# A change to a kernel

A Trainium2 kernel in raw Bass. Each change is traced through the code before it is run; then its result is given, and at the end why.

## The kernel

This version passes the check below. Parts that the changes do not touch are left out, as marked.

~~~python
from contextlib import ExitStack
import concourse.bass as bass
from concourse import mybir
F32 = mybir.dt.float32
F32R = mybir.dt.float32r
BF16 = mybir.dt.bfloat16
U32 = mybir.dt.uint32
I32 = mybir.dt.int32
ALU = mybir.AluOpType
ACT = mybir.ActivationFunctionType
AX = mybir.AxisListType
P = 128
EPS = 1e-5
ROUTER_TEMP = 1.5
MASKED = -1e30
PAIRS = 8
TOP = 2
BLOCKS = 2
ROWS = BLOCKS * P
WBUFS = 4
YBUFS = 4
FIN = 4
NO_TOKEN = 1e6
def postln_block(nc, x, wq, wk, wv, bq, bk, bv, wo, bo, gamma, beta, router_wt, w1, w2, out):
    SEQS, S, D = x.shape
    TILES = S // P
    HD = wq.shape[1]
    HEADS = 2 * PAIRS
    DH = HD // HEADS
    E = router_wt.shape[1]
    HID = w1.shape[1] // E
    CH = HID // P
    assert (S, D, DH, E, CH, TILES) == (256, P, 64, PAIRS, 4, 2)
    QUADS = PAIRS // 2
    LAST = SEQS * QUADS
    SCALE = DH ** -0.5
    TOKENS = SEQS * S
    CAP = TOKENS + ROWS
    TAIL = ROWS + 3 * S
    LINE = D + 5
    TOK, SLOT, GATE, MORE, KEEP = D, D + 1, D + 2, D + 3, D + 4
    NJ = (TOP * TOKENS + E * (ROWS - 1)) // ROWS
    COUNTED = SEQS - 3
    NJ1 = -(-(TOP * COUNTED * S - E * (ROWS - 1)) // ROWS)
    STEPS_PER_EXPERT = -(-TOKENS // ROWS)
    FINS = TOKENS // P // FIN
    queue = nc.dram_tensor("queue", (E * CAP + ROWS, LINE), F32, kind="Internal").ap()
    y_tok = nc.dram_tensor("y_tok", (TOP * TOKENS, D), F32, kind="Internal").ap()
    with ExitStack() as ctx:
        def sb(name, shape, dt=F32):
            return ctx.enter_context(nc.sbuf_tensor(name, shape, dt))
        def psum(name, shape):
            return ctx.enter_context(nc.psum_tensor(name, shape, F32))
        def sem(name):
            return ctx.enter_context(nc.semaphore(name))
        f_y = sb("f_y", [P, FINS, TOP, FIN * D])
        early_use = f_y[:].rearrange("p f k d -> p (f k d)")
        wqkv_raw = early_use[:, 0:3 * HD].rearrange("p (i c) -> p i c", i=3)
        ot = early_use[:, 3 * HD:3 * HD + 2 * PAIRS * S].rearrange("p (a c t) -> p a c t", a=2, c=PAIRS)
        v = early_use[:, 7 * HD:7 * HD + TILES * HD].rearrange("p (k c) -> p k c", k=TILES)
        wqkv_hi = sb("wqkv_hi", [P, 3, HD], F32R)
        wqkv_lo = sb("wqkv_lo", [P, 3, HD], F32R)
# ... lines 63 to 138 left out
        t_past = sb("t_past", [P, NJ1, E])
        t_expert = sb("t_expert", [P, NJ])
# ... lines 141 to 165 left out
        ps_s = psum("ps_s", [P, 2, 2, 512])
        ps_a = psum("ps_a", [P, 2, 512])
        ps_b = psum("ps_b", [P, 512])
        ps_f = psum("ps_f", [P, 512])
        x_loaded = [sem("x_loaded_even"), sem("x_loaded_odd")]
        attn_w_loaded = [sem("attn_w_loaded_first"), sem("attn_w_loaded_second")]
        small_loaded = sem("small_loaded")
        wo_loaded = sem("wo_loaded")
        spare_zeroed = sem("spare_zeroed")
# ... lines 175 to 178 left out
        attn_w_hi = sem("attn_w_hi")
        attn_w_lo = sem("attn_w_lo")
# ... lines 181 to 195 left out
        pt_first_done = sem("pt_first_done")
        v_done = sem("v_done")
        xt_hi_done = sem("xt_hi_done")
        xnt_done = sem("xnt_done")
# ... lines 200 to 203 left out
        probs_done = sem("probs_done")
        res_done = sem("res_done")
        xt_lo_done = sem("xt_lo_done")
# ... lines 207 to 257 left out
        def expert_out(j, i):
            return (ps_b if j % 2 == 0 else ps_a[:, 1])[:, i * P:(i + 1) * P]
        def logits_at(n):
            if n < SEQS:
                return ps_s[:, 1, 0, 384:384 + TILES * E]
            return ps_a[:, 1, 0:TILES * E] if n == SEQS else ps_f[:, 256:256 + TILES * E]
        def ranks_at(n):
            return ps_s[:, 1, 0, 384:384 + (TILES + 1) * E] if n < SEQS else ps_f[:, 384:384 + (TILES + 1) * E]
        def projection_at(n, i):
            return ps_f[:, 0:D] if n < SEQS else ps_f[:, i * D:(i + 1) * D]
        def sequences(step):
            for n in range(SEQS):
                for q in range(QUADS):
                    step(n, q, n * QUADS + q)
        MID = range(1, SEQS)
        LATE = range(2, SEQS)
        @block.sync
        def _(sp):
            for n in range(2):
                sp.dma_start(x_raw[:, n], x[n].rearrange("(i p) d -> p i d", p=P)).then_inc(x_loaded[n], 16)
            for half in range(2):
                cols = slice(half * 512, (half + 1) * 512)
                for i, w in enumerate((wq, wk, wv)):
                    sp.dma_start(wqkv_raw[:, i, cols], w[:, cols]).then_inc(attn_w_loaded[half], 16)
            sp.dma_start(wo_sb[:], wo.rearrange("p (c d) -> p c d", c=PAIRS)).then_inc(wo_loaded, 16)
            sp.wait_ge(consts_ready, 1)
            sp.dma_start(queue[E * CAP:E * CAP + ROWS].rearrange("(i p) d -> p i d", p=P),
                         empty[:, 0:BLOCKS]).then_inc(spare_zeroed, 16)
            def step(n, q, d):
                if q == 0 and 1 <= n < SEQS - 1:
                    sp.wait_ge(xt_ready, n)
                    sp.wait_ge(xb_done, n)
                    sp.dma_start(x_raw[:, (n + 1) % 2], x[n + 1].rearrange("(i p) d -> p i d", p=P)
                                 ).then_inc(x_loaded[(n + 1) % 2], 16)
                if q == 3 and n == SEQS - 2:
                    sp.wait_ge(tail_done, 1)
                    for e in range(E):
                        tail = sp.value_load(t_tail[0:1, e:e + 1], min_val=0, max_val=E * CAP - TAIL)
                        sp.dma_start(queue[bass.ds(tail, TAIL), :].rearrange("(p i) d -> p (i d)", p=P),
                                     empty[:].rearrange("p i d -> p (i d)")).then_inc(tails_zeroed, 16)
            sequences(step)
            def load_weights(j):
                buf = j % WBUFS
                if j >= WBUFS:
                    sp.wait_ge(m_rows_ready, j - WBUFS + 1)
                col = sp.value_load(tab_w[0:1, j:j + 1], min_val=0, max_val=(E - 1) * HID)
                sp.dma_start(m_w1[:, buf, :], w1[:, bass.ds(col, HID)]).then_inc(m_w_loaded[buf], 16)
                sp.dma_start(m_w2[:, buf, :], w2[:, bass.ds(col, HID)]).then_inc(m_w_loaded[buf], 16)
# ... lines 306 to 342 left out
        def _(pool):
# ... lines 344 to 381 left out
            LINKS = 8
# ... lines 383 to 420 left out
            def residual_input(n):
                pool.wait_ge(bo_done, 1)
                if n >= 1:
                    pool.wait_ge(res_done, n * TILES)
                pool.wait_ge(x_loaded[n % 2], (n // 2 + 1) * 16)
                for i in range(TILES):
                    ins = pool.tensor_tensor(xb[:, i, :], x_raw[:, n % 2, i, :], bo_sb[:], ALU.add)
                ins.then_inc(xb_done, 1)
            def step(n, q, d):
                if q == 3 and n in MID:
                    norm(n)
                if q == 3 and n < SEQS:
                    residual_input(n)
                if q == 3 and n in LATE:
                    send_tokens(n)
# ... lines 436 to 458 left out
        def _(act):
# ... lines 460 to 462 left out
            def evacuate_qk(d, pair):
                c = d % QUADS * 2 + pair
                act.wait_ge(qk_ready, d * 2 + pair + 1)
                act.activation(qk[:, pair, 0, :], ps_a[:, pair, 0:S], ACT.Identity, bias=bq_sb[:, c:c + 1])
                act.activation(qk[:, pair, 1, :], ps_a[:, pair, S:2 * S], ACT.Identity, bias=bk_sb[:, c:c + 1]
                               ).then_inc(qk_done, 1)
            def evacuate_second_v(count, half):
                act.wait_ge(v_ready, count)
                act.activation(v[:, 1, half * 512:(half + 1) * 512], ps_f[:], ACT.Copy).then_inc(v_done, 1)
            def exponentials(d, pair, h):
                row = probs[:, d % 2, pair, h, :]
                act.wait_ge(max_done, d * 4 + pair * 2 + h + 1)
                act.activation(row[:, 0:2 * P], row[:, 0:2 * P], ACT.Exp, scale=-1.0,
                               bias=neg_max[:, pair, h, 0:1], accum_out=sums[:, d % 2, pair, h, 0:1])
                act.activation(row[:, 2 * P:3 * P], row[:, 2 * P:3 * P], ACT.Exp, scale=-1.0,
                               bias=neg_max[:, pair, h, 1:2], accum_out=sums[:, d % 2, pair, h, 1:2]
                               ).then_inc(exp_done, 1)
            act.wait_ge(xt_ready, 1)
            act.activation(xt_hi[:, 0, :], ps_f[:, 0:S], ACT.Copy).then_inc(xt_hi_done, 1)
            act.wait_ge(small_loaded, 16 * 7)
            act.wait_ge(biases_ready, 1)
            evacuate_qk(0, 0)
            evacuate_qk(0, 1)
            def router_exponentials(n):
                act.wait_ge(r_diff_done, n - 1)
                act.activation(r_exp[:], r_diff[:], ACT.Exp, scale=1.0 / ROUTER_TEMP).then_inc(r_exp_done, 1)
            def copy_outputs(d):
                par, first = (d - 2) // QUADS % 2, (d - 2) % QUADS * 2
                act.wait_ge(o_ready, d - 1)
                act.activation(ot[:, par, first:first + 2, :].rearrange("p c t -> p (c t)"), ps_b[:], ACT.Copy
                               ).then_inc(ot_done, 1)
            def first_pt(d):
                act.wait_ge(pt_first_ready, d)
                act.activation(pt[:, 0], ps_s[:, 0, :, 0:3 * P], ACT.Copy).then_inc(pt_first_done, 1)
            def step(n, q, d):
                if q == 1 and n in LATE:
                    router_exponentials(n)
                if d < LAST:
                    for h in range(2):
                        exponentials(d, 0, h)
                if 2 <= d < LAST + 2:
                    copy_outputs(d)
                if q == 2 and n + 1 < SEQS:
                    act.wait_ge(xt_ready, n + 2)
                    act.activation(xt_hi[:, (n + 1) % 2, :], ps_f[:, 0:S], ACT.Copy).then_inc(xt_hi_done, 1)
                if d < LAST:
                    for h in range(2):
                        exponentials(d, 1, h)
                if d + 1 < LAST:
                    evacuate_qk(d + 1, 0)
                if q == 3 and n in MID:
                    act.wait_ge(zt_ready, n)
                if 1 <= d <= LAST:
                    first_pt(d)
                if q == 3 and n in MID:
                    act.activation(xnt[:].rearrange("p (i t) -> p i t", i=TILES), ps_s[:, 0, :, 3 * P:4 * P],
                                   ACT.Identity, scale=gamma_sb[:, 0:1], bias=beta_sb[:, 0:1]).then_inc(xnt_done, 1)
                if d + 1 < LAST:
                    evacuate_qk(d + 1, 1)
                if q == 0 and n < SEQS:
                    evacuate_second_v(n * 4 + 2, 0)
                if q == 3 and n < SEQS:
                    evacuate_second_v(n * 4 + 4, 1)
            sequences(step)
            def affine(j):
                act.wait_ge(m_xt_ready, j + 1)
                act.activation(m_xnt[:, j % 2, :], ps_a[:, 0, 0:ROWS], ACT.Identity, scale=gamma_sb[:, 0:1],
                               bias=beta_sb[:, 0:1]).then_inc(m_xnt_done, 1)
# ... lines 531 to 535 left out
            for j in range(NJ):
                for c in range(CH):
                    act.wait_ge(m_z_ready, j * CH + c + 1)
                    if j >= 1:
                        act.wait_ge(m_h_done, (j - 1) * CH + c + 1)
                    act.activation(m_tanh[:, c, :], ps_s[:, c // 2, c % 2, 0:ROWS], ACT.Tanh, scale=0.5
                                   ).then_inc(m_tanh_done, 1)
                if j + 1 < NJ:
                    affine(j + 1)
                if j == 2:
                    act.wait_ge(zt_ready, SEQS)
                    act.activation(xnt[:], ps_f[:, 0:S], ACT.Identity, scale=gamma_sb[:, 0:1],
                                   bias=beta_sb[:, 0:1]).then_inc(xnt_done, 1)
                if j == 4:
                    router_exponentials(SEQS + 1)
# ... lines 551 to 556 left out
                ins.then_inc(f_out_done, 1)
        @block.vector
        def _(dve):
            def split_attn_weights(half):
                cols = slice(half * 512, (half + 1) * 512)
                dve.wait_ge(attn_w_loaded[half], 16 * 3)
                dve.tensor_scalar(wqkv_hi[:, 0, cols], wqkv_raw[:, 0, cols], SCALE, None, ALU.mult)
                dve.tensor_copy(wqkv_hi[:, 1:3, cols], wqkv_raw[:, 1:3, cols]).then_inc(attn_w_hi, 1)
                dve.wait_ge(attn_w_hi, half + 1)
                dve.scalar_tensor_tensor(out=wqkv_lo[:, 0, cols], in0=wqkv_raw[:, 0, cols], scalar=SCALE,
                                         in1=wqkv_hi[:, 0, cols].bitcast(F32), op0=ALU.mult,
                                         op1=ALU.subtract)
                dve.tensor_tensor(wqkv_lo[:, 1:3, cols], wqkv_raw[:, 1:3, cols],
                                  wqkv_hi[:, 1:3, cols].bitcast(F32), ALU.subtract).then_inc(attn_w_lo, 1)
            def rest_of_xt(count, par):
                dve.wait_ge(xt_hi_done, count)
                dve.tensor_tensor(xt_lo[:, par, :], ps_f[:, 0:S], xt_hi[:, par, :].bitcast(F32), ALU.subtract
                                  ).then_inc(xt_lo_done, 1)
            split_attn_weights(0)
            rest_of_xt(1, 0)
            dve.wait_ge(small_loaded, 16 * 7)
            dve.tensor_scalar(bq_sb[:], bq_raw[:], SCALE, None, ALU.mult).then_inc(biases_ready, 1)
            dve.tensor_copy(bv_wide[:], bv_sb[:].unsqueeze(2).to_broadcast([P, PAIRS, P])).then_inc(bv_wide_done, 1)
            links = 0
            def link(ins):
                nonlocal links
                ins.then_inc(t_link, 1)
                links += 1
                dve.wait_ge(t_link, links)
            def cumulate(steps):
                link(dve.tensor_tensor(t_cumpart[:], steps.unsqueeze(1).to_broadcast([P, E, E]), upto[:], ALU.mult))
                link(dve.tensor_reduce(t_cum[:], t_cumpart[:], AX.X, ALU.add))
            def find_experts(first, last):
                n = last - first
                link(dve.tensor_tensor(t_past[:, 0:n], t_cum[:].unsqueeze(1).to_broadcast([P, n, E]),
                                       step_no[:, 0:n].unsqueeze(2).to_broadcast([P, n, E]), ALU.is_le))
                link(dve.tensor_reduce(t_expert[:, first:last], t_past[:, 0:n], AX.X, ALU.add))
            def find_offsets(first, last):
                n = last - first
                link(dve.tensor_tensor(t_part[:, 0:n], t_past[:, 0:n], t_jump[:].unsqueeze(1).to_broadcast([P, n, E]),
                                       ALU.mult))
                link(dve.tensor_reduce(t_offset[:, first:last], t_part[:, 0:n], AX.X, ALU.add))
            def first_table(part):
                if part == 0:
                    link(dve.tensor_tensor(t_used[:], t_count[:].unsqueeze(2).to_broadcast([P, E, STEPS_PER_EXPERT]),
                                           step_rows[:].unsqueeze(1).to_broadcast([P, E, STEPS_PER_EXPERT]), ALU.is_ge))
                    link(dve.tensor_reduce(t_steps[:], t_used[:], AX.X, ALU.add))
                    cumulate(t_steps[:])
                if part == 1:
                    link(dve.tensor_scalar(t_jump[:], t_steps[:], -float(ROWS), float(CAP), ALU.mult, ALU.add))
                    find_experts(0, NJ1)
                if part == 2:
                    find_offsets(0, NJ1)
                    link(dve.scalar_tensor_tensor(out=t_row[:, 0:NJ1], in0=step_no[:, 0:NJ1], scalar=float(ROWS),
                                                  in1=t_offset[:, 0:NJ1], op0=ALU.mult, op1=ALU.add))
                if part == 3:
                    dve.tensor_scalar(tab_w[:, 0:NJ1], t_expert[0:1, 0:NJ1], float(E - 1), float(HID), ALU.min, ALU.mult)
                    dve.tensor_scalar(tab_x[:, 0:NJ1], t_row[0:1, 0:NJ1], float(E * CAP), None, ALU.min
                                      ).then_inc(first_table_done, 1)
            def second_table(part):
# ... lines 617 to 628 left out
                if part == 3:
                    link(dve.tensor_tensor(t_skip[:], t_steps[:], t_taken[:, 1:E + 1], ALU.subtract))
                    link(dve.tensor_scalar(t_jump[:], t_skip[:], -float(ROWS), float(CAP), ALU.mult, ALU.add))
                    find_experts(NJ1, NJ)
                if part == 4:
                    find_offsets(NJ1, NJ)
                    link(dve.tensor_scalar(t_line[:, NJ1:NJ], step_no[:, 0:NJ - NJ1], t_taken[:, 0:1], float(ROWS),
# ... lines 636 to 642 left out
            def masked_maximum(d, pair, h):
                row = probs[:, d % 2, pair, h, :]
                dve.tensor_tensor_reduce(out=row[:, 0:2 * P], in0=ps_s[:, pair, h, 0:2 * P],
                                         in1=mask[:].rearrange("p a b -> p (a b)"), scale=-1.0,
                                         scalar=-MASKED, op0=ALU.add, op1=ALU.min,
                                         accum_out=neg_max[:, pair, h, 0:1])
                dve.tensor_tensor_reduce(out=row[:, 2 * P:3 * P], in0=ps_s[:, pair, h, 2 * P:3 * P],
                                         in1=mask[:, 1, :], scale=-1.0, scalar=-MASKED, op0=ALU.add,
                                         op1=ALU.min, accum_out=neg_max[:, pair, h, 1:2]).then_inc(max_done, 1)
            def normalise(d, pair):
                dve.wait_ge(exp_done, d * 4 + pair * 2 + 2)
                dve.reciprocal(inv_sums[:, d % 2, pair], sums[:, d % 2, pair]).then_inc(inv_done, 1)
                dve.wait_ge(inv_done, d * 2 + pair + 1)
                for h in range(2):
                    row = probs[:, d % 2, pair, h, :]
                    dve.tensor_scalar(row[:, 0:2 * P], row[:, 0:2 * P], inv_sums[:, d % 2, pair, h, 0:1], None, ALU.mult)
                    ins = dve.tensor_scalar(row[:, 2 * P:3 * P], row[:, 2 * P:3 * P],
                                            inv_sums[:, d % 2, pair, h, 1:2], None, ALU.mult)
                ins.then_inc(probs_done, 1)
            def evacuate_first_v(count, half):
                dve.wait_ge(v_ready, count)
                dve.tensor_copy(v[:, 0, half * 512:(half + 1) * 512], ps_f[:]).then_inc(v_done, 1)
# ... lines 665 to 691 left out
            def variance(n, q):
                if q == 2:
                    dve.wait_ge(res_done, n * TILES - 1)
                    dve.bn_stats(stats[:, 0, :], res[:, 0, :])
                if q == 3:
                    dve.wait_ge(res_done, n * TILES)
                    dve.bn_stats(stats[:, 1, :], res[:, 1, :]).then_inc(stats_done, 1)
                    dve.wait_ge(stats_done, n)
                    if n >= 2:
                        dve.wait_ge(z_done, n - 1)
                    for i in range(TILES):
                        ins = dve.bn_aggr(mv[:, i, :], stats[:, i, :])
                    ins.then_inc(mv_done, 1)
            def slots(n, q):
                if q == 3:
# ... lines 707 to 711 left out
                    dve.wait_ge(slot_part_done, n - 1)
                    dve.tensor_reduce(slot_f[:], slot_part[:], AX.X, ALU.add).then_inc(slot_f_done, 1)
                    dve.wait_ge(slot_f_done, n - 1)
                    if n >= 4:
# ... lines 716 to 722 left out
                                      ).then_inc(slots_done, 1)
                    if n == SEQS - 2:
                        dve.tensor_copy(t_tail[:], next_slot[0:1, (n + 1) % 2, :]).then_inc(tail_done, 1)
                        link(dve.scalar_tensor_tensor(out=t_count[:], in0=next_slot[:, (n + 1) % 2, :], scalar=-float(ROWS),
                                                      in1=expert_base[:], op0=ALU.add, op1=ALU.subtract))
            def router_difference(n):
                dve.wait_ge(logits_ready, n - 1)
                logits = logits_at(n).rearrange("p (i e) -> p i e", i=TILES)
                dve.tensor_reduce(r_negmax[:], logits, AX.X, ALU.max, negate=True).then_inc(r_negmax_done, 1)
                dve.wait_ge(r_negmax_done, n - 1)
                dve.tensor_tensor(r_diff[:], logits, r_negmax[:].unsqueeze(2).to_broadcast([P, TILES, E]),
                                  ALU.add).then_inc(r_diff_done, 1)
            def places(n):
                dve.wait_ge(ranks_ready, n - 1)
                if n >= 3:
                    dve.wait_ge(ranks_done, n - 2)
                dve.tensor_tensor(slot_if[:], ranks_at(n)[:, 0:TILES * E].rearrange("p (i e) -> p i e", i=TILES),
                                  next_slot[:, n % 2, :].unsqueeze(1).to_broadcast([P, TILES, E]), ALU.add)
                dve.tensor_tensor(next_slot[:, (n + 1) % 2, :], ranks_at(n)[:, TILES * E:(TILES + 1) * E],
                                  next_slot[:, n % 2, :], ALU.add).then_inc(ranks_done, 1)
            def second_pt(d):
                dve.wait_ge(pt_second_ready, d)
                dve.tensor_copy(pt[:, 1], ps_s[:, 1, :, 0:3 * P]).then_inc(pt_second_done, 1)
            def residual(n, i):
                dve.wait_ge(proj_ready, (n - 1) * TILES + (i + 1 if n < SEQS else TILES))
                if i == 0:
                    dve.wait_ge(xb_done, n)
                    if n >= 2:
                        dve.wait_ge(z_done, n - 1)
                dve.tensor_tensor(res[:, i, :], projection_at(n, i), xb[:, i, :], ALU.add).then_inc(res_done, 1)
            def step(n, q, d):
                if n in MID:
                    variance(n, q)
                if n == SEQS - 1 and q == 3:
                    first_table(3)
                if d < LAST:
                    dve.wait_ge(scores_ready, d * 2 + 1)
                    masked_maximum(d, 0, 0)
                    masked_maximum(d, 0, 1)
                    dve.wait_ge(scores_ready, d * 2 + 2)
                    masked_maximum(d, 1, 0)
                    masked_maximum(d, 1, 1)
                    normalise(d, 0)
                if n in LATE:
                    router(n, q)
                    slots(n, q)
                if n == 0 and q == 1:
                    dve.wait_ge(bo_ready, 1)
                    dve.tensor_tensor(bo_sb[:], ps_f[:, 0:D], bo_sb[:], ALU.add).then_inc(bo_done, 1)
                if q == 2 and n + 1 < SEQS:
                    rest_of_xt(n + 2, (n + 1) % 2)
                if q == 0 and n < SEQS:
                    evacuate_first_v(n * 4 + 1, 0)
                if q == 3 and n < SEQS:
                    evacuate_first_v(n * 4 + 3, 1)
                if d < LAST:
                    normalise(d, 1)
                if d >= 1:
                    second_pt(d)
                if n == SEQS - 1 and q < 3:
                    first_table(q)
                if q == 0 and n in LATE:
                    router_difference(n)
                if q == 2 and n in LATE:
                    places(n)
                if q in (1, 2) and n in MID:
                    residual(n, q - 1)
                if d == 0:
                    split_attn_weights(1)
            sequences(step)
            def destinations(j):
                dve.wait_ge(m_x_loaded[j % WBUFS], (j // WBUFS + 1) * 16)
                line = m_x[:, j % WBUFS]
                dve.scalar_tensor_tensor(out=m_second[:, j % 2, :], in0=line[:, :, SLOT], scalar=t_row[:, j:j + 1],
                                         in1=row_no[:], op0=ALU.subtract, op1=ALU.is_equal
                                         ).then_inc(m_second_done, 1)
                dve.wait_ge(m_second_done, j + 1)
                if j >= 2 * YBUFS:
                    dve.wait_ge(m_y_sent[j % YBUFS], (j // YBUFS - 1) * BLOCKS * 16)
                dve.scalar_tensor_tensor(out=m_dest[:, j % (2 * YBUFS), :], in0=m_second[:, j % 2, :], scalar=float(TOKENS),
                                         in1=line[:, :, TOK], op0=ALU.mult, op1=ALU.add).then_inc(m_dest_done, 1)
                if j >= 2:
                    dve.wait_ge(m_keep_done, j - 1)
                dve.scalar_tensor_tensor(out=m_scale[:, j % 2, :], in0=m_second[:, j % 2, :], scalar=1.0,
                                         in1=line[:, :, KEEP], op0=ALU.subtract, op1=ALU.mult
                                         ).then_inc(m_scale_done, 1)
                dve.tensor_tensor(m_extra[:, j % 2, :], m_second[:, j % 2, :], line[:, :, MORE], ALU.mult
                                  ).then_inc(m_extra_done, 1)
                dve.wait_ge(m_extra_done, j + 1)
                dve.tensor_tensor(m_gate[:, j % 4, :], m_extra[:, j % 2, :], line[:, :, GATE], ALU.add
                                  ).then_inc(m_gate_done, 1)
            def keep(j):
                dve.wait_ge(m_scale_done, j + 1)
                if j >= 3:
                    dve.wait_ge(m_rows_done, j - 2)
                for i in range(BLOCKS):
                    ins = dve.tensor_scalar(m_keep[:, j % 3, i, :], m_x[:, j % WBUFS, i, 0:D],
                                            m_scale[:, j % 2, i:i + 1], None, ALU.mult)
                ins.then_inc(m_keep_done, 1)
# ... lines 822 to 887 left out
        def _(pe):
            def product(dst, terms):
                for i, (lhs, rhs) in enumerate(terms):
                    ins = pe.matmul(dst, lhs, rhs, start=(i == 0), stop=(i == len(terms) - 1))
                return ins
            def split_terms(hi, lo, rhs_hi, rhs_lo):
                return [(hi, rhs_hi), (hi, rhs_lo), (lo, rhs_hi)]
            def qk_projection(par, c, pair):
                cols = slice(c * P, (c + 1) * P)
                for i in range(2):
                    ins = product(ps_a[:, pair, i * S:(i + 1) * S],
                                  split_terms(wqkv_hi[:, i, cols], wqkv_lo[:, i, cols],
                                              xt_hi[:, par, :], xt_lo[:, par, :]))
                ins.then_inc(qk_ready, 1)
            def v_projection(par, half, tile):
                toks, cols = slice(tile * P, (tile + 1) * P), slice(half * 512, (half + 1) * 512)
                product(ps_f[:], split_terms(xt_hi[:, par, toks], xt_lo[:, par, toks], wqkv_hi[:, 2, cols],
                                             wqkv_lo[:, 2, cols])).then_inc(v_ready, 1)
# ... lines 906 to 914 left out
            def attention_output(c, pair):
                for k, dst, src in ((0, slice(0, 2 * P), slice(0, 2 * P)), (1, slice(P, 2 * P), slice(2 * P, 3 * P))):
                    for h in range(2):
                        r = slice(h * DH, (h + 1) * DH)
                        cols = slice(pair * S + dst.start, pair * S + dst.stop)
                        ins = pe.matmul(ps_b[r, cols], v[:, k, c * P + h * DH:c * P + (h + 1) * DH], pt[:, pair, h, src],
                                        start=(k == 0), stop=(k == 1), skip_group_check=True)
                return ins
            def transpose_probs(buf, pair):
                for h in range(2):
                    for dst, src in ((0, 2 * P), (P, 0), (2 * P, P)):
                        ins = pe.transpose(ps_s[:, pair, h, dst:dst + P], probs[:, buf, pair, h, src:src + P], ident[:])
                return ins
            def router_logits(n):
                for i in range(TILES):
                    ins = pe.matmul(logits_at(n)[:, i * E:(i + 1) * E], xnt[:, i * P:(i + 1) * P],
                                    rw_sb[:], start=True, stop=True)
                ins.then_inc(logits_ready, 1)
# ... lines 933 to 940 left out
            def output_projection(n, i):
                par = (n - 1) % 2
                product(projection_at(n, i), [(ot[:, par, c, i * P:(i + 1) * P], wo_sb[:, c, :]) for c in range(PAIRS)]
                        ).then_inc(proj_ready, 1)
            def transpose_input(n):
                for i in range(TILES):
                    ins = pe.transpose(ps_f[:, i * P:(i + 1) * P], x_raw[:, n % 2, i, :], ident[:])
                ins.then_inc(xt_ready, 1)
            def first_filler(n, q):
                if q == 0 and n < SEQS:
                    if n == 0:
                        pe.wait_ge(xt_lo_done, 1)
                    else:
                        pe.wait_ge(v_done, n * 4)
                    v_projection(n % 2, 0, 0)
                if q == 1 and n == 0:
                    pe.wait_ge(v_done, 2)
                    pe.wait_ge(wo_loaded, 16)
                    pe.wait_ge(bv_wide_done, 1)
                    product(ps_f[:, 0:D], [(bv_wide[:, c, :], wo_sb[:, c, :]) for c in range(PAIRS)]).then_inc(bo_ready, 1)
                if q == 2 and n + 1 < SEQS:
                    if n == 0:
                        pe.wait_ge(bo_done, 1)
                    else:
                        pe.wait_ge(res_done, n * TILES - 1)
                    pe.wait_ge(x_loaded[(n + 1) % 2], ((n + 1) // 2 + 1) * 16)
                    transpose_input(n + 1)
                if q == 3 and n < SEQS:
                    if n == 0:
                        pe.wait_ge(xt_lo_done, 2)
                    else:
                        pe.wait_ge(res_done, n * TILES)
                    v_projection(n % 2, 1, 0)
            def second_filler(n, q):
                if q == 0 and n < SEQS:
                    pe.wait_ge(v_done, n * 4 + 1)
                    v_projection(n % 2, 0, 1)
                if q == 1 and n in MID:
                    pe.wait_ge(v_done, min(n * 4 + 2, SEQS * 4))
                    pe.wait_ge(ot_done, n * QUADS)
                    output_projection(n, 0)
                if q == 2 and n in MID:
                    if n + 1 < SEQS:
                        pe.wait_ge(xt_lo_done, n + 2)
                    else:
                        pe.wait_ge(res_done, n * TILES - 1)
                    output_projection(n, 1)
                if q == 3 and n < SEQS:
                    pe.wait_ge(v_done, n * 4 + 3)
                    v_projection(n % 2, 1, 1)
            def step(n, q, d):
                if d < LAST:
                    for pair in range(2):
                        pe.wait_ge(qk_done, d * 2 + pair + 1)
                        if d >= 2:
                            pe.wait_ge((pt_first_done, pt_second_done)[pair], d - 1)
                        if pair == 0 and q == 0 and n >= 2:
                            pe.wait_ge(xnt_done, n - 1)
                        if pair == 1 and q == 1 and n in LATE:
                            pe.wait_ge(r_diff_done, n - 1)
                        if pair == 1 and q == 3 and n in LATE:
                            pe.wait_ge(ranks_done, n - 1)
                        scores(pair)
                if 2 <= d < LAST + 2:
                    pe.wait_ge(pt_first_done, d - 1)
                    pe.wait_ge(pt_second_done, d - 1)
                    if q == 2:
                        pe.wait_ge(v_done, n * 4 + 2)
                    if q == 0:
                        pe.wait_ge(v_done, n * 4)
                    if d >= 3:
                        pe.wait_ge(ot_done, d - 2)
                    for pair in range(2):
                        ins = attention_output((d - 2) % QUADS * 2 + pair, pair)
                    ins.then_inc(o_ready, 1)
                first_filler(n, q)
                if d + 1 < LAST:
                    if q == 3:
                        pe.wait_ge(xt_lo_done, n + 2)
                    if d == 1:
                        pe.wait_ge(attn_w_lo, 2)
                    for pair in range(2):
                        qk_projection((d + 1) // QUADS % 2, (d + 1) % QUADS * 2 + pair, pair)
                if 1 <= d <= LAST:
                    pe.wait_ge(probs_done, d * 2 - 1)
                    pe.wait_ge(max_done, min(d * 4 + 2, LAST * 4))
                    transpose_probs((d - 1) % 2, 0).then_inc(pt_first_ready, 1)
                if q == 3 and n in MID:
                    pe.wait_ge(z_done, n)
                    for i in range(TILES):
                        ins = pe.transpose(ps_s[:, 0, i, 3 * P:4 * P], z[:, (n - 1) % 2, i, 0:D], ident[:])
                    ins.then_inc(zt_ready, 1)
                if 1 <= d <= LAST:
                    pe.wait_ge(max_done, min(d * 4 + 4, LAST * 4))
                if q == 0 and n in LATE:
                    pe.wait_ge(xnt_done, n - 1)
                    router_logits(n)
                if q == 2 and n in LATE:
                    pe.wait_ge(r_diff_done, n - 1)
                    pe.wait_ge(chosen_any_done, n - 1)
                    ranks(n)
                if 1 <= d <= LAST:
                    pe.wait_ge(probs_done, d * 2)
                    transpose_probs((d - 1) % 2, 1).then_inc(pt_second_ready, 1)
                second_filler(n, q)
            pe.wait_ge(consts_ready, 1)
            pe.wait_ge(x_loaded[0], 16)
            transpose_input(0)
            pe.wait_ge(attn_w_lo, 1)
            pe.wait_ge(xt_lo_done, 1)
            qk_projection(0, 0, 0)
            qk_projection(0, 1, 1)
            sequences(step)
            def transpose_x(j):
                pe.wait_ge(m_x_loaded[j % WBUFS], (j // WBUFS + 1) * 16)
                if j >= 1:
                    pe.wait_ge(m_xnt_done, j)
                for i in range(BLOCKS):
                    ins = pe.transpose(ps_a[:, 0, i * P:(i + 1) * P], m_x[:, j % WBUFS, i, 0:D], ident[:])
                ins.then_inc(m_xt_ready, 1)
            def hidden(j):
                pe.wait_ge(m_w_loaded[j % WBUFS], (j // WBUFS + 1) * 32)
                pe.wait_ge(m_xnt_done, j + 1)
                for c in range(CH):
                    if j >= 1:
                        pe.wait_ge(m_h_done, (j - 1) * CH + c + 1)
                    pe.matmul(ps_s[:, c // 2, c % 2, 0:ROWS], m_w1[:, j % WBUFS, c * P:(c + 1) * P], m_xnt[:, j % 2, :],
                              start=True, stop=True).then_inc(m_z_ready, 1)
            def output(j):
                if j >= 2:
                    pe.wait_ge(m_rows_done, j - 1)
                for c in range(CH):
                    pe.wait_ge(m_h_done, j * CH + c + 1)
                    for i in range(BLOCKS):
                        ins = pe.matmul(expert_out(j, i), m_h[:, j % 2, c, i * P:(i + 1) * P],
# ... lines 1076 to 1079 left out
            def step_outputs(d):
                pe.wait_ge(pt_first_done, d - 1)
                pe.wait_ge(pt_second_done, d - 1)
                pe.wait_ge(ot_done, d - 2)
                for pair in range(2):
                    ins = attention_output((d - 2) % QUADS * 2 + pair, pair)
                ins.then_inc(o_ready, 1)
            pe.wait_ge(v_done, SEQS * 4)
            step_outputs(LAST)
            transpose_x(0)
            pe.wait_ge(max_done, LAST * 4)
            pe.wait_ge(probs_done, LAST * 2 - 1)
            transpose_probs((LAST - 1) % 2, 0).then_inc(pt_first_ready, 1)
            pe.wait_ge(xnt_done, SEQS - 1)
            router_logits(SEQS)
            pe.wait_ge(probs_done, LAST * 2)
            transpose_probs((LAST - 1) % 2, 1).then_inc(pt_second_ready, 1)
            step_outputs(LAST + 1)
            for j in range(NJ):
                hidden(j)
                if j == 0:
                    pe.wait_ge(ot_done, LAST)
                    for i in range(TILES):
                        output_projection(SEQS, i)
                if j + 1 < NJ:
                    transpose_x(j + 1)
                if j == 1:
                    pe.wait_ge(r_diff_done, SEQS - 1)
                    pe.wait_ge(chosen_any_done, SEQS - 1)
                    pe.wait_ge(res_done, SEQS * TILES)
                    ranks(SEQS)
                if j == 2:
# ... lines 1112 to 1116 left out
                if j == 3:
                    pe.wait_ge(xnt_done, SEQS)
                    router_logits(SEQS + 1)
                if j == 6:
# ... lines 1121 to 1126 left out
def kernel(L0_attn_x, L0_attn_Wq, L0_attn_Wk, L0_attn_Wv, L0_attn_bq, L0_attn_bk, L0_attn_bv, L0_attn_Wo,
# ... lines 1128 to 1131 left out
    def columns(a, n):
        a = np.asarray(a)
        return a.reshape(n, P, -1).transpose(1, 0, 2).reshape(P, -1)
    def by_input(w):
        w = np.asarray(w)
        return w.transpose(1, 0, 2).reshape(P, -1)
    ins = {
        "x": L0_attn_x,
        "wq": by_input(L0_attn_Wq), "wk": by_input(L0_attn_Wk), "wv": by_input(L0_attn_Wv),
        "bq": columns(L0_attn_bq, PAIRS), "bk": columns(L0_attn_bk, PAIRS), "bv": columns(L0_attn_bv, PAIRS),
        "wo": columns(L0_attn_Wo, PAIRS),
        "bo": np.broadcast_to(np.asarray(L0_attn_bo), (P, P)),
# ... lines 1144 to 1150 left out
    for name, a in ins.items():
        a = np.ascontiguousarray(a)
        arrays["in_" + name] = a
        args.append(nc.dram_tensor("in_" + name, a.shape, mybir.dt.from_np(a.dtype), kind="ExternalInput").ap())
    shape = arrays["in_x"].shape
    out = nc.dram_tensor("out_x", shape, F32, kind="ExternalOutput").ap()
# ... lines 1157 to 1160 left out
~~~

## The check

Each version is built for the chip and then run in the instruction-level simulator with its race detector on. The run must end, and the outputs must be finite and agree with the reference within bounds. A version can fail by a data race, a semaphore race, a deadlock, NaN or inf, wrong values, a read of memory that it has not written, or a refusal by the build. The simulator fills memory that was never written with NaN and refuses most reads of bytes that still belong to an earlier tile. The race detector takes semaphore waits and drains, with what follows from them, as order. Queue order serves between TensorE's matmuls and transposes, except in the row-tile case below; on another engine it does not order a compute instruction's write after an earlier compute instruction's read, whatever the distance. It also counts as data races, when nothing orders them, two engines on one PSUM bank and 32-partition quadrant, reads included; two matmuls from different row tiles of one tiling mode into one bank and quadrant; and two Pool instructions in which different Q7 cores both read or both write the same 16 partitions, the cores being counted from each operand's start partition. A wait on an engine's compute instruction covers its earlier compute instructions. Most reads of SBUF or PSUM bytes last written under another tensor's name are refused, padding included.

## Change 1, to the kernel above

~~~diff
--- before.py
+++ after.py
@@ -40,7 +40,7 @@
     LINE = D + 5
     TOK, SLOT, GATE, MORE, KEEP = D, D + 1, D + 2, D + 3, D + 4
     NJ = (TOP * TOKENS + E * (ROWS - 1)) // ROWS
-    COUNTED = SEQS - 3
+    COUNTED = SEQS - 4
     NJ1 = -(-(TOP * COUNTED * S - E * (ROWS - 1)) // ROWS)
     STEPS_PER_EXPERT = -(-TOKENS // ROWS)
     FINS = TOKENS // P // FIN
@@ -168,7 +168,7 @@
         ps_b = psum("ps_b", [P, 512])
         ps_f = psum("ps_f", [P, 512])
         x_loaded = [sem("x_loaded_even"), sem("x_loaded_odd")]
-        attn_w_loaded = [sem("attn_w_loaded_first"), sem("attn_w_loaded_second")]
+        attn_w_loaded = [sem("attn_w_loaded_%d" % i) for i in range(6)]
         small_loaded = sem("small_loaded")
         wo_loaded = sem("wo_loaded")
         spare_zeroed = sem("spare_zeroed")
@@ -273,12 +273,14 @@
         LATE = range(2, SEQS)
         @block.sync
         def _(sp):
-            for n in range(2):
+            def load_x(n):
                 sp.dma_start(x_raw[:, n], x[n].rearrange("(i p) d -> p i d", p=P)).then_inc(x_loaded[n], 16)
+            load_x(0)
             for half in range(2):
                 cols = slice(half * 512, (half + 1) * 512)
                 for i, w in enumerate((wq, wk, wv)):
-                    sp.dma_start(wqkv_raw[:, i, cols], w[:, cols]).then_inc(attn_w_loaded[half], 16)
+                    sp.dma_start(wqkv_raw[:, i, cols], w[:, cols]).then_inc(attn_w_loaded[half * 3 + i], 16)
+            load_x(1)
             sp.dma_start(wo_sb[:], wo.rearrange("p (c d) -> p c d", c=PAIRS)).then_inc(wo_loaded, 16)
             sp.wait_ge(consts_ready, 1)
             sp.dma_start(queue[E * CAP:E * CAP + ROWS].rearrange("(i p) d -> p i d", p=P),
@@ -479,6 +481,12 @@
                                ).then_inc(exp_done, 1)
             act.wait_ge(xt_ready, 1)
             act.activation(xt_hi[:, 0, :], ps_f[:, 0:S], ACT.Copy).then_inc(xt_hi_done, 1)
+            for half in range(2):
+                cols = slice(half * 512, (half + 1) * 512)
+                for i in range(3):
+                    act.wait_ge(attn_w_loaded[half * 3 + i], 16)
+                    act.activation(wqkv_hi[:, i, cols], wqkv_raw[:, i, cols], ACT.Copy, scale=SCALE if i == 0 else 1.0
+                                   ).then_inc(attn_w_hi, 1)
             act.wait_ge(small_loaded, 16 * 7)
             act.wait_ge(biases_ready, 1)
             evacuate_qk(0, 0)
@@ -505,6 +513,8 @@
                 if q == 2 and n + 1 < SEQS:
                     act.wait_ge(xt_ready, n + 2)
                     act.activation(xt_hi[:, (n + 1) % 2, :], ps_f[:, 0:S], ACT.Copy).then_inc(xt_hi_done, 1)
+                if q == 2 and n == SEQS - 1:
+                    evacuate_second_v(n * 4 + 4, 1)
                 if d < LAST:
                     for h in range(2):
                         exponentials(d, 1, h)
@@ -521,7 +531,7 @@
                     evacuate_qk(d + 1, 1)
                 if q == 0 and n < SEQS:
                     evacuate_second_v(n * 4 + 2, 0)
-                if q == 3 and n < SEQS:
+                if q == 3 and n < SEQS - 1:
                     evacuate_second_v(n * 4 + 4, 1)
             sequences(step)
             def affine(j):
@@ -557,25 +567,28 @@
                 ins.then_inc(f_out_done, 1)
         @block.vector
         def _(dve):
-            def split_attn_weights(half):
+            def rest_of_weights(half, i):
                 cols = slice(half * 512, (half + 1) * 512)
-                dve.wait_ge(attn_w_loaded[half], 16 * 3)
-                dve.tensor_scalar(wqkv_hi[:, 0, cols], wqkv_raw[:, 0, cols], SCALE, None, ALU.mult)
-                dve.tensor_copy(wqkv_hi[:, 1:3, cols], wqkv_raw[:, 1:3, cols]).then_inc(attn_w_hi, 1)
-                dve.wait_ge(attn_w_hi, half + 1)
-                dve.scalar_tensor_tensor(out=wqkv_lo[:, 0, cols], in0=wqkv_raw[:, 0, cols], scalar=SCALE,
-                                         in1=wqkv_hi[:, 0, cols].bitcast(F32), op0=ALU.mult,
-                                         op1=ALU.subtract)
-                dve.tensor_tensor(wqkv_lo[:, 1:3, cols], wqkv_raw[:, 1:3, cols],
-                                  wqkv_hi[:, 1:3, cols].bitcast(F32), ALU.subtract).then_inc(attn_w_lo, 1)
+                dve.wait_ge(attn_w_hi, half * 3 + i + 1)
+                if i == 0:
+                    ins = dve.scalar_tensor_tensor(out=wqkv_lo[:, 0, cols], in0=wqkv_raw[:, 0, cols], scalar=SCALE,
+                                                   in1=wqkv_hi[:, 0, cols].bitcast(F32), op0=ALU.mult, op1=ALU.subtract)
+                else:
+                    ins = dve.tensor_tensor(wqkv_lo[:, i, cols], wqkv_raw[:, i, cols], wqkv_hi[:, i, cols].bitcast(F32),
+                                            ALU.subtract)
+                ins.then_inc(attn_w_lo, 1)
             def rest_of_xt(count, par):
                 dve.wait_ge(xt_hi_done, count)
                 dve.tensor_tensor(xt_lo[:, par, :], ps_f[:, 0:S], xt_hi[:, par, :].bitcast(F32), ALU.subtract
                                   ).then_inc(xt_lo_done, 1)
-            split_attn_weights(0)
             rest_of_xt(1, 0)
+            rest_of_weights(0, 0)
+            rest_of_weights(0, 1)
             dve.wait_ge(small_loaded, 16 * 7)
             dve.tensor_scalar(bq_sb[:], bq_raw[:], SCALE, None, ALU.mult).then_inc(biases_ready, 1)
+            rest_of_weights(0, 2)
+            for i in range(3):
+                rest_of_weights(1, i)
             dve.tensor_copy(bv_wide[:], bv_sb[:].unsqueeze(2).to_broadcast([P, PAIRS, P])).then_inc(bv_wide_done, 1)
             links = 0
             def link(ins):
@@ -586,11 +599,12 @@
             def cumulate(steps):
                 link(dve.tensor_tensor(t_cumpart[:], steps.unsqueeze(1).to_broadcast([P, E, E]), upto[:], ALU.mult))
                 link(dve.tensor_reduce(t_cum[:], t_cumpart[:], AX.X, ALU.add))
-            def find_experts(first, last):
+            def past_experts(first, last):
                 n = last - first
                 link(dve.tensor_tensor(t_past[:, 0:n], t_cum[:].unsqueeze(1).to_broadcast([P, n, E]),
                                        step_no[:, 0:n].unsqueeze(2).to_broadcast([P, n, E]), ALU.is_le))
-                link(dve.tensor_reduce(t_expert[:, first:last], t_past[:, 0:n], AX.X, ALU.add))
+            def count_experts(first, last):
+                link(dve.tensor_reduce(t_expert[:, first:last], t_past[:, 0:last - first], AX.X, ALU.add))
             def find_offsets(first, last):
                 n = last - first
                 link(dve.tensor_tensor(t_part[:, 0:n], t_past[:, 0:n], t_jump[:].unsqueeze(1).to_broadcast([P, n, E]),
@@ -600,16 +614,20 @@
                 if part == 0:
                     link(dve.tensor_tensor(t_used[:], t_count[:].unsqueeze(2).to_broadcast([P, E, STEPS_PER_EXPERT]),
                                            step_rows[:].unsqueeze(1).to_broadcast([P, E, STEPS_PER_EXPERT]), ALU.is_ge))
+                if part == 1:
                     link(dve.tensor_reduce(t_steps[:], t_used[:], AX.X, ALU.add))
+                if part == 2:
                     cumulate(t_steps[:])
-                if part == 1:
                     link(dve.tensor_scalar(t_jump[:], t_steps[:], -float(ROWS), float(CAP), ALU.mult, ALU.add))
-                    find_experts(0, NJ1)
-                if part == 2:
+                if part == 4:
+                    past_experts(0, NJ1)
+                if part == 5:
+                    count_experts(0, NJ1)
+                if part == 6:
                     find_offsets(0, NJ1)
                     link(dve.scalar_tensor_tensor(out=t_row[:, 0:NJ1], in0=step_no[:, 0:NJ1], scalar=float(ROWS),
                                                   in1=t_offset[:, 0:NJ1], op0=ALU.mult, op1=ALU.add))
-                if part == 3:
+                if part == 7:
                     dve.tensor_scalar(tab_w[:, 0:NJ1], t_expert[0:1, 0:NJ1], float(E - 1), float(HID), ALU.min, ALU.mult)
                     dve.tensor_scalar(tab_x[:, 0:NJ1], t_row[0:1, 0:NJ1], float(E * CAP), None, ALU.min
                                       ).then_inc(first_table_done, 1)
@@ -629,7 +647,8 @@
                 if part == 3:
                     link(dve.tensor_tensor(t_skip[:], t_steps[:], t_taken[:, 1:E + 1], ALU.subtract))
                     link(dve.tensor_scalar(t_jump[:], t_skip[:], -float(ROWS), float(CAP), ALU.mult, ALU.add))
-                    find_experts(NJ1, NJ)
+                    past_experts(NJ1, NJ)
+                    count_experts(NJ1, NJ)
                 if part == 4:
                     find_offsets(NJ1, NJ)
                     link(dve.tensor_scalar(t_line[:, NJ1:NJ], step_no[:, 0:NJ - NJ1], t_taken[:, 0:1], float(ROWS),
@@ -723,6 +742,7 @@
                                       ).then_inc(slots_done, 1)
                     if n == SEQS - 2:
                         dve.tensor_copy(t_tail[:], next_slot[0:1, (n + 1) % 2, :]).then_inc(tail_done, 1)
+                    if n == SEQS - 3:
                         link(dve.scalar_tensor_tensor(out=t_count[:], in0=next_slot[:, (n + 1) % 2, :], scalar=-float(ROWS),
                                                       in1=expert_base[:], op0=ALU.add, op1=ALU.subtract))
             def router_difference(n):
@@ -754,7 +774,7 @@
                 if n in MID:
                     variance(n, q)
                 if n == SEQS - 1 and q == 3:
-                    first_table(3)
+                    first_table(7)
                 if d < LAST:
                     dve.wait_ge(scores_ready, d * 2 + 1)
                     masked_maximum(d, 0, 0)
@@ -773,22 +793,20 @@
                     rest_of_xt(n + 2, (n + 1) % 2)
                 if q == 0 and n < SEQS:
                     evacuate_first_v(n * 4 + 1, 0)
-                if q == 3 and n < SEQS:
+                if q == (3 if n < SEQS - 1 else 1):
                     evacuate_first_v(n * 4 + 3, 1)
                 if d < LAST:
                     normalise(d, 1)
                 if d >= 1:
                     second_pt(d)
-                if n == SEQS - 1 and q < 3:
-                    first_table(q)
+                if SEQS - 2 <= n and d < LAST - 1:
+                    first_table(d - (SEQS - 2) * QUADS)
                 if q == 0 and n in LATE:
                     router_difference(n)
                 if q == 2 and n in LATE:
                     places(n)
                 if q in (1, 2) and n in MID:
                     residual(n, q - 1)
-                if d == 0:
-                    split_attn_weights(1)
             sequences(step)
             def destinations(j):
                 dve.wait_ge(m_x_loaded[j % WBUFS], (j // WBUFS + 1) * 16)
@@ -949,7 +967,7 @@
             def first_filler(n, q):
                 if q == 0 and n < SEQS:
                     if n == 0:
-                        pe.wait_ge(xt_lo_done, 1)
+                        pe.wait_ge(attn_w_lo, 3)
                     else:
                         pe.wait_ge(v_done, n * 4)
                     v_projection(n % 2, 0, 0)
@@ -965,8 +983,15 @@
                         pe.wait_ge(res_done, n * TILES - 1)
                     pe.wait_ge(x_loaded[(n + 1) % 2], ((n + 1) // 2 + 1) * 16)
                     transpose_input(n + 1)
-                if q == 3 and n < SEQS:
+                if q == 1 and n == SEQS - 1:
+                    pe.wait_ge(v_done, n * 4 + 2)
+                    v_projection(n % 2, 1, 0)
+                if q == 2 and n == SEQS - 1:
+                    pe.wait_ge(res_done, n * TILES - 1)
+                    v_projection(n % 2, 1, 1)
+                if q == 3 and n < SEQS - 1:
                     if n == 0:
+                        pe.wait_ge(attn_w_lo, 6)
                         pe.wait_ge(xt_lo_done, 2)
                     else:
                         pe.wait_ge(res_done, n * TILES)
@@ -976,16 +1001,16 @@
                     pe.wait_ge(v_done, n * 4 + 1)
                     v_projection(n % 2, 0, 1)
                 if q == 1 and n in MID:
-                    pe.wait_ge(v_done, min(n * 4 + 2, SEQS * 4))
+                    pe.wait_ge(v_done, n * 4 + (2 if n < SEQS - 1 else 3))
                     pe.wait_ge(ot_done, n * QUADS)
                     output_projection(n, 0)
                 if q == 2 and n in MID:
                     if n + 1 < SEQS:
                         pe.wait_ge(xt_lo_done, n + 2)
                     else:
-                        pe.wait_ge(res_done, n * TILES - 1)
+                        pe.wait_ge(v_done, n * 4 + 4)
                     output_projection(n, 1)
-                if q == 3 and n < SEQS:
+                if q == 3 and n < SEQS - 1:
                     pe.wait_ge(v_done, n * 4 + 3)
                     v_projection(n % 2, 1, 1)
             def step(n, q, d):
@@ -1018,7 +1043,7 @@
                     if q == 3:
                         pe.wait_ge(xt_lo_done, n + 2)
                     if d == 1:
-                        pe.wait_ge(attn_w_lo, 2)
+                        pe.wait_ge(attn_w_lo, 5)
                     for pair in range(2):
                         qk_projection((d + 1) // QUADS % 2, (d + 1) % QUADS * 2 + pair, pair)
                 if 1 <= d <= LAST:
@@ -1046,8 +1071,8 @@
             pe.wait_ge(consts_ready, 1)
             pe.wait_ge(x_loaded[0], 16)
             transpose_input(0)
-            pe.wait_ge(attn_w_lo, 1)
             pe.wait_ge(xt_lo_done, 1)
+            pe.wait_ge(attn_w_lo, 2)
             qk_projection(0, 0, 0)
             qk_projection(0, 1, 1)
             sequences(step)
@@ -1058,10 +1083,10 @@
                 for i in range(BLOCKS):
                     ins = pe.transpose(ps_a[:, 0, i * P:(i + 1) * P], m_x[:, j % WBUFS, i, 0:D], ident[:])
                 ins.then_inc(m_xt_ready, 1)
-            def hidden(j):
+            def hidden(j, chunks=range(CH)):
                 pe.wait_ge(m_w_loaded[j % WBUFS], (j // WBUFS + 1) * 32)
                 pe.wait_ge(m_xnt_done, j + 1)
-                for c in range(CH):
+                for c in chunks:
                     if j >= 1:
                         pe.wait_ge(m_h_done, (j - 1) * CH + c + 1)
                     pe.matmul(ps_s[:, c // 2, c % 2, 0:ROWS], m_w1[:, j % WBUFS, c * P:(c + 1) * P], m_xnt[:, j % 2, :],
@@ -1094,14 +1119,19 @@
             router_logits(SEQS)
             pe.wait_ge(probs_done, LAST * 2)
             transpose_probs((LAST - 1) % 2, 1).then_inc(pt_second_ready, 1)
+            pe.wait_ge(pt_first_done, LAST)
+            hidden(0, range(0, 2))
             step_outputs(LAST + 1)
+            hidden(0, range(2, CH))
             for j in range(NJ):
-                hidden(j)
+                if j >= 1:
+                    hidden(j)
                 if j == 0:
+                    transpose_x(1)
                     pe.wait_ge(ot_done, LAST)
                     for i in range(TILES):
                         output_projection(SEQS, i)
-                if j + 1 < NJ:
+                if 1 <= j < NJ - 1:
                     transpose_x(j + 1)
                 if j == 1:
                     pe.wait_ge(r_diff_done, SEQS - 1)
~~~

### Trace

**1. The hunks.**
- `COUNTED = SEQS - 4`: shrinks `NJ1`, the middle size of `t_past`.
- `attn_w_loaded` becomes six semaphores, one per weight DMA; `x[1]` loads after the weights.
- ScalarE now writes `wqkv_hi` with six copies, `attn_w_hi` 1..6, before `evacuate_qk(0, 0)`.
- ScalarE's last `evacuate_second_v` moves to `q == 2` for the last sequence.
- VectorE `rest_of_weights` writes `wqkv_lo`, `attn_w_lo` 1..6, all before the loop.
- `find_experts` is split; `first_table` has parts 0..7; `t_count` is written at `n == SEQS - 3`.
- VectorE's last `evacuate_first_v` moves to `q == 1`.
- TensorE: new `attn_w_lo` counts; the last sequence's second-half V products move to `q == 1` and `q == 2` (`ps_f`, `v_done`, `res_done`).
- Tail: `hidden(0)` is split around `step_outputs(LAST + 1)` (`ps_s`); `transpose_x(1)` moves earlier (`ps_a[:, 0]`).

**2. Weights at the start.** Each DMA has its own semaphore and ScalarE waits for the full 16. The `attn_w_lo` order is (0,0), (0,1), (0,2), (1,0), (1,1), (1,2), giving 1..6. `qk_projection(0, 0, 0)` needs q and k of half 0: wait 2. `v_projection(0, 0, 0)` needs 3. At `d == 1` columns 512 upward of q and k need 5. The half-1 V product at `n == 0, q == 3` needs 6. Each `lo` op waited on its `attn_w_hi`, so `hi` is covered too. The dropped `xt_lo_done >= 1` in `first_filler` is still waited before the loop.

Is there a cycle through `biases_ready`? VectorE raises it after `attn_w_hi >= 2`; ScalarE's six copies wait only on DMAs. No cycle. The write of a F32R tile by a ScalarE Copy has the same form as the write of `xt_hi`, whose declaration is left out; the Trainium skill does not say more on it.

**3. Aliases of `wqkv_raw`.** HD = 1024. Raw is 0..3072 of `early_use`, `ot` is 3072..7168, `v` is 7168..9216. The ranges are disjoint, so nothing overwrites raw while it is read.

**4. Does `t_past` hold the second table?** `t_past` is `[P, NJ1, E]`, and `past_experts(NJ1, NJ)` slices `0:NJ - NJ1`. NJ = (512·SEQS + 2040) // 256 = 2·SEQS + 7. Before, NJ1 = ceil(2(SEQS−3) − 7.97) = 2·SEQS − 13, remainder 20, which needs SEQS ≥ 17. After, NJ1 = 2·SEQS − 15, remainder 22, which needs SEQS ≥ 19. SEQS is not printed. FINS = SEQS/2 makes it even, and `f_y` takes 2·SEQS KiB a partition. SEQS = 18 would overflow the slice; 20 and above fit (32 gives 49 ≥ 22). This stays open on an unprinted number, with one bad value among the legal ones.

**5. `t_count` and the table parts.** `places(n)` adds the ranks of sequence n−2 into `next_slot[(n+1) % 2]`. At `n = SEQS-3` it holds sequences 0..SEQS−5, which is SEQS−4 sequences, equal to `COUNTED`. The wait that orders this read lies in `slots`, lines left out; the hunk keeps the read at the same place in `q == 3`. Parts run at d = LAST−8..LAST−2 as 0..6, part 3 is empty, part 7 runs at d = LAST−1. Every step of parts 0..6 is a `link`, so each read follows its write. `t_jump` in part 2 reads `t_steps`, linked in part 1.

**6. `ps_f` in the last sequence, n = SEQS−1.**
- q0: product half 0 tile 0, VectorE copy (`v_done` 4n+1), tile 1, ScalarE copy (4n+2).
- q1 `first_filler`: waits 4n+2, writes (`v_ready` 4n+3). VectorE copies (4n+3). `second_filler` waits 4n+3, then `output_projection(n, 0)`. VectorE `residual(n, 0)` gives `res_done` = 2n−1.
- q2 `first_filler`: waits `res_done >= n * TILES - 1`, writes (`v_ready` 4n+4). ScalarE copies (4n+4). `second_filler` waits 4n+4, then `output_projection(n, 1)`, read by `residual(n, 1)`.

Each write of the bank follows the last read. `v_done` is raised by two engines; increment 4n+4 follows `v_ready` 4n+4, which TensorE issues after its wait on 4n+3 in q1, so the increments form one chain.

**7. Does the earlier V copy overwrite half 1 of `v` while it is read?** `attention_output` at step d uses quad (d−2) % 4. At q0 it reads c = 4, 5 (columns 512..768) and at q1 c = 6, 7 (768..1024) of sequence n−1. In q1 these matmuls stand before `first_filler` in TensorE's program. The Trainium skill, "TensorE: Matmul & The Clock Gate", states that matmuls start and end in program order. So `v_ready >= 4n+3` covers them, and VectorE's write of `v[:, 0, 512:1024]` comes after. ScalarE's write at 4n+4 is later still. The readers of the new half are `step_outputs(LAST)` and `(LAST + 1)`, behind `pe.wait_ge(v_done, SEQS * 4)`.

**8. Cycles in q1 and q2.** VectorE in q1 waits for `v_ready` 4n+3 before `normalise(d, 1)`. TensorE reaches that product needing only `qk_done`, `r_diff_done` (q0), `pt_*_done` d−1, `ot_done` d−2 and `v_done` 4n+2, all from earlier steps. Its `probs_done >= 2d` is `normalise(d-1, 1)`.

ScalarE in q2 waits for `v_ready` 4n+4 before `exponentials(d, 1, h)`. TensorE needs `res_done` 2n−1 from VectorE's q1, which needs `proj_ready` and `pt_second_ready` from TensorE's q1, and `exp_done` from ScalarE's q1. `ot_done >= 4n` came from `copy_outputs(4n+1)`. None lies behind ScalarE's new wait, so all are met.

**9. `hidden(0, range(0, 2))`.** It writes `ps_s[:, 0, 0:2, 0:256]`. The last reader of these columns is `first_pt(LAST)`, and `pe.wait_ge(pt_first_done, LAST)` stands just before. The `xnt` read of those banks is covered by `xnt_done >= SEQS - 1`. Chunks 2 and 3 write `ps_s[:, 1]` after `step_outputs(LAST + 1)` waited `pt_second_done >= LAST`. `m_z_ready` still counts 1..4 in chunk order.

Can the new wait `m_xnt_done >= 1` block `o_ready`? ScalarE's lines 531 to 535 are left out. `affine(0)` needs `m_xt_ready >= 1` from `transpose_x(0)`, issued earlier. A cycle would need the final `copy_outputs(LAST + 1)` to precede `affine(0)`, which the printed lines do not show. ScalarE's Tanh reads of pair-0 banks meet no TensorE write there, since `step_outputs` writes `ps_b`.

**10. `transpose_x(1)` earlier.** It waits `m_xnt_done >= 1`, closing the read of `ps_a[:, 0]` by `affine(0)`, and `m_x_loaded[1] >= 16`, which depends on the first table; the row loads are left out. The `output_projection(SEQS, i)` into `ps_f` keeps `ot_done >= LAST`. The last `ps_f` reader is now `residual(SEQS-1, 1)` in q2. `norm(n)` at q3 produces `z` from `res`, and TensorE's `z_done >= n` at q3 follows `variance`'s `res_done >= n * TILES`, though `norm` itself is left out. The removed `res_done` wait at q3 is thus replaced by that chain.

**11. Weighing.** No printed line gives a fault. The riskiest new access is the q1 overwrite of half 1 of `v`, closed by `dve.wait_ge(v_ready, count)` with TensorE's program order; next is `hidden(0, range(0, 2))`, closed by `pe.wait_ge(pt_first_done, LAST)`. Open points are the unprinted order of ScalarE's tail (a deadlock if unfavourable), the size of `t_past` at SEQS = 18, and the chain in step 10. The forecast is a pass.

Verdict before the run: it passes the check (chance of passing: 77 in 100).

### Result

The version failed with a data race.

~~~text
PsumBankConflict: PSUM bank conflict (core 0): PE WRITE(ps_s) and the earlier Activation READ(ps_s) both use PSUM bank 0, partitions 0-31, and nothing orders them: the earlier instruction is Activation instruction #1959 and engine PE is only synchronized with Activation instructions through #1958.
Prior Instruction I-7567 : ACT Activation out=[dt.float32@xnt_set:[[256, 128], [1, 256]]] in=[dt.float32@ps_s_set+384:[[2048, 128], [512, 2], [1, 128]], dt.float32@beta_sb_set:[[1, 128], [1, 1]], dt.float32@gamma_sb_set:[[1, 128], [1, 1]], 0] func=ActivationFunctionType.Identity  update:S[xnt_done]++1
Current Instruction I-24510 :  PE Matmult wait:S[probs_done]>=255 out=[dt.float32@ps_s_set:[[2048, 128], [1, 128]]] in=[dt.float32@ident_set:[[128, 128], [1, 128]], dt.float32@probs_set+1792:[[3072, 128], [1, 128]]] start_tensor_calc=True stop_tensor_calc=True is_transpose=True tile_size=(128, 128) tile_position=(0, 0) 
~~~

## Trying a fix

The message's `probs_done>=255` on the PE instruction is `LAST * 2 - 1`, so `LAST` is 128 and `SEQS` is 32. The PE write is the tail's `transpose_probs((LAST - 1) % 2, 0)`. Activation #1959 is the `xnt` write at `n == SEQS - 1`, reading `ps_s` from column 384; #1958, `first_pt(LAST - 1)`, is covered by `pt_first_done >= LAST - 1`. Before, `pe.wait_ge(v_done, SEQS * 4)` covered #1959, because ScalarE's last `evacuate_second_v` followed it at `q == 3`. The change moved that copy to `q == 2`. The wait for `xnt_done >= SEQS - 1` stands only after the transposes. The repair must put it before them. This keeps the earlier V copy. The tail's `ps_s[:, 1]`, `ps_a`, `ps_b` and `ps_f` writes have other covering waits in print.

~~~diff
--- before.py
+++ after.py
@@ -1114,7 +1114,7 @@
             transpose_x(0)
             pe.wait_ge(max_done, LAST * 4)
+            pe.wait_ge(xnt_done, SEQS - 1)
             pe.wait_ge(probs_done, LAST * 2 - 1)
             transpose_probs((LAST - 1) % 2, 0).then_inc(pt_first_ready, 1)
-            pe.wait_ge(xnt_done, SEQS - 1)
             router_logits(SEQS)
             pe.wait_ge(probs_done, LAST * 2)
~~~

The moved wait counts the 31 `xnt` writes of the loop, so the last read of both pair-0 banks ends before the transposes, and `router_logits(SEQS)` stays covered. ScalarE reaches that write from `zt_ready` and `pt_first_ready` increments issued in the loop, so no cycle arises. The remaining risk is a second fault behind this one, most likely the left-out ScalarE order around `hidden(0, range(0, 2))`. A pass is likely. Chance of passing: 88 in 100.

The patched version passed the check.

The pass bears out that the missing order was the fault. The patch cures it: the same wait now stands before the pair-0 transposes, so they can no longer overlap the loop's last `xnt` activation. No part of the change is given up. The deadlock risk that the forecast saw in left-out ScalarE lines did not appear. The hunks were run only together, and the patched version was not run on a chip.

## Why change 1 failed

The deciding rule comes from the check: two unordered engines on one PSUM bank and quadrant race, reads included, though the columns here are disjoint. Before the change, ScalarE's program order behind `v_done` protected the read. The Trainium skill, "PSUM — Partial Sum Buffer", agrees that different addresses in one bank and quadrant collide, with status 1004 and wrong reads, so on a chip an overlap in time would mostly return wrong data.

The trace in hindsight. No step visited the tail's first `transpose_probs`, an unchanged line whose protection the change removed. Step 7 took `pe.wait_ge(v_done, SEQS * 4)` only as the guard of `v`: "The readers of the new half are `step_outputs(LAST)` and `(LAST + 1)`". It did not ask which ScalarE instructions that wait used to cover.

Step 9 says "The `xnt` read of those banks is covered by `xnt_done >= SEQS - 1`". That holds for `hidden(0, range(0, 2))`, but the failing tail has the transpose into the same banks one line above that wait. Step 11's "No printed line gives a fault" is thus false.

The open points were not faults: SEQS = 32 gives NJ1 = 49 against 22, and the patched version keeps the lines of steps 9 and 10 on deadlock and `ps_f`.

To carry over. When a change moves the instruction that raises a semaphore earlier in its engine's queue, list the instructions of that engine that each wait on it no longer covers. Check them against what the waiting engine, and the engines that later wait on it, do after that wait, until another wait covers them, unchanged lines included: in PSUM by bank and quadrant, reads included, and in SBUF by bytes where one of the two writes.
